# A change to a kernel

A Trainium2 kernel in raw Bass. Each change is traced through the code before it is run; then its result is given, and at the end why.

## The inputs

The reference program's inputs, by name, type and shape:

~~~text
x: float32 [2, 256, 256]
ctx_768: float32 [2, 4096, 192]
mask_BxS_bf1: bool [2, 256]
mask_BxS2_bf1: bool [2, 4096]
L0_xattn_Wq: float32 [256, 256]
L0_xattn_bq: float32 [256]
L0_xattn_Wk: float32 [192, 256]
L0_xattn_bk: float32 [256]
L0_xattn_Wv: float32 [192, 256]
L0_xattn_bv: float32 [256]
L0_xattn_Wo: float32 [256, 256]
L0_xattn_bo: float32 [256]
L0_attn_Uq: float32 [8, 32, 32]
L0_attn_Vq: float32 [8, 32, 32]
L0_attn_bq: float32 [8, 32]
L0_attn_Uk: float32 [8, 32, 32]
L0_attn_Vk: float32 [8, 32, 32]
L0_attn_bk: float32 [8, 32]
L0_attn_Uv: float32 [8, 32, 32]
L0_attn_Vv: float32 [8, 32, 32]
L0_attn_bv: float32 [8, 32]
L0_ffn_gate_w: float32 [16, 256]
L0_ffn_w1: float32 [16, 256, 128]
L0_ffn_w3: float32 [16, 256, 128]
L0_ffn_w2: float32 [16, 128, 256]
L1_xattn_Wq: float32 [256, 128]
L1_xattn_Wk: float32 [192, 128]
L1_xattn_Wv: float32 [192, 256]
L1_xattn_W_film_in: float32 [256, 512]
L1_xattn_b_film_in: float32 [512]
L1_xattn_W_film_out: float32 [256, 512]
L1_xattn_b_film_out: float32 [512]
L1_xattn_g_norm_in: float32 [256]
L1_xattn_b_norm_in: float32 [256]
L1_xattn_g_norm_out: float32 [256]
L1_xattn_b_norm_out: float32 [256]
L1_xattn_g_ffn: float32 [256]
L1_xattn_b_ffn: float32 [256]
L1_xattn_W1: float32 [256, 1024]
L1_xattn_b1: float32 [1024]
L1_xattn_W2: float32 [1024, 256]
L1_xattn_b2: float32 [256]
L1_xattn_log_dt: float32 [256]
L1_xattn_A_re: float32 [256, 64]
L1_xattn_A_im: float32 [256, 64]
L1_xattn_C_re: float32 [256, 64]
L1_xattn_C_im: float32 [256, 64]
L1_xattn_D_skip: float32 [256]
L1_xattn_mod_gate: float32 []
L1_attn_W_Q: float32 [8, 256, 32]
L1_attn_W_K: float32 [8, 256, 32]
L1_attn_W_V: float32 [8, 256, 32]
L1_attn_W_G: float32 [256, 256]
L1_attn_W_O: float32 [256, 256]
L1_attn_gn_weight: float32 [256]
L1_attn_gn_bias: float32 [256]
L1_ffn_W: float32 [32, 256, 256]
L1_ffn_b: float32 [32, 256]
L1_ffn_ids: int32 [8]
L1_ffn_weights: float32 [8]
~~~

## The kernel

This version passes the check below. Parts that the changes do not touch are left out, as marked.

~~~python
import math
import numpy as np
import concourse.bass as bass
from concourse import mybir
F32 = mybir.dt.float32
BF16 = mybir.dt.bfloat16
F32R = mybir.dt.float32r
I32 = mybir.dt.int32
U8 = mybir.dt.uint8
BYTES = {F32: 4, F32R: 4, BF16: 2, I32: 4, U8: 1}
ALU = mybir.AluOpType
ACT = mybir.ActivationFunctionType
AX = mybir.AxisListType
P = 128
# ... lines 15 to 18 left out
S = 256
# ... lines 20 to 22 left out
H0, D0 = 16, 16
# ... lines 24 to 26 left out
NH = NB * H0
NCH = S2 // P
VW = D0 + 1
NSTK = 3
STACK = ((0, 0, 0), (D0, 1, 0), (2 * D0 + 1, 0, 1))
MAX_ROW = 2 * D0
NROW = NSTK * D0 + 1
# ... lines 34 to 36 left out
        self.sem, self.base, self.n = sem, base, 0
    def up(self, ins, by=1):
        self.n += by
        return ins.then_inc(self.sem, by)
    def at(self, n):
        return self.sem, self.base + n
# ... lines 43 to 45 left out
    def do(self, ins, flag=None):
        flag = flag or self.own
# ... lines 48 to 52 left out
    def then(self, ins, flag=None):
# ... lines 54 to 60 left out
    base = ((np.arange(0, width, 2) + 0.4 * width) / (1.4 * width))[:, None]
# ... lines 62 to 73 left out
def build(nc, ins, out):
# ... lines 75 to 78 left out
    def sb(name, shape, dt=F32):
        size = -(-math.prod(shape[1:]) * BYTES[dt] // 32) * 32
        spot[0] += size
        assert spot[0] <= END, (name, spot[0] - END)
        return nc.alloc_sbuf_tensor_at(name, shape, dt, offset=spot[0] - size)
    def phase_begins(at=None):
# ... lines 85 to 91 left out
    def flag(name):
        f = Flag(*idle.pop(0)) if idle else Flag(nc.alloc_semaphore(name), 0)
        flags[-1].append(f)
        return f
# ... lines 96 to 104 left out
    bank = nc.alloc_psum_tensor("bank", [P, 8, 512], F32)
    ident = sb("ident", [P, P])
# ... lines 107 to 115 left out
    x_in, ident_made, identb_made = flag("x_in"), flag("ident_made"), flag("identb_made")
    zeros_made, ones_made = flag("zeros_made"), flag("ones_made")
    ln_var, ln_root, ln_made = flag("ln_var"), flag("ln_root"), flag("ln_made")
    turned, xT_made = flag("turned"), flag("xT_made")
    proj_made, x_added = flag("proj_made"), flag("x_added")
    vec = Steps(dve, flag("vec"))
    gps = Steps(pool, flag("gps"))
    def start_vector():
# ... lines 124 to 126 left out
        identb_made.up(dve.tensor_copy(identb[:, :], ident[:, :]))
    def start_pool():
        gps.then(pool.memset(ident[:, :], 0.0))
        ident_made.up(pool.affine_select(out=ident[:, :], in_=ident[:, :], compare_op=ALU.not_equal, fill=1.0,
# ... lines 131 to 140 left out
    def norm_apply(dst, src):
        dve.wait_ge(*ln_root.at(ln_var.n))
        vec.then(dve.reciprocal(rstd[:, :], rstd[:, :]))
# ... lines 144 to 152 left out
    def turn_tensor(src, banks=(0, 1)):
        for kt in range(2):
            for i in range(NT):
                t = pe.transpose(bank[:, banks[kt], i * P:(i + 1) * P], src(i, kt), ident[:, :])
            turned.up(t)
    def turn_scalar(k, banks=(0, 1)):
        for kt in range(2):
            act.wait_ge(*turned.at(2 * k + kt + 1))
# ... lines 161 to 169 left out
    def add_vector(k, first_bank):
        for i in range(NT):
            dve.wait_ge(*proj_made.at(NT * k + i + 1))
            vec.do(dve.tensor_tensor(x[:, i, :], bank[:, first_bank + i, 0:D], x[:, i, :], ALU.add), x_added)
# ... lines 174 to 196 left out
    def s4_vector():
# ... lines 198 to 225 left out
        rabs_made.up(dve.reciprocal(rabs[:, :], g1[:, :]))
    def s4_tensor():
        pe.wait_ge(*wch_made.at(4))
        for k, src in enumerate(s4_src):
# ... lines 230 to 232 left out
            t = pe.transpose(bank[:, 7, k % 4 * P:(k % 4 + 1) * P], src[:, :, :].rearrange("p t n -> p (t n)"), ident[:, :])
            if k in (3, 5):
                s4_turned.up(t)
    def s4_scalar():
        for k, dst in enumerate(s4_dst):
            if k == 4:
                yield
            act.wait_ge(*s4_turned.at(k // 4 + 1))
            s4T_made.up(act.copy(dst[:, :], bank[:, 7, k % 4 * P:(k % 4 + 1) * P]))
    phase_begins()
    V = sb("V", [P, NB * NCH, H0, VW])
    heads_base = spot[0]
    ks = [sb("ks0", [P, S2], F32R)]
    spot[0] = LATER + 2 * 4 * LB * 32 * 4
    qs = [sb(f"qs{j}", [P, S], F32R) for j in range(3)]
    assert spot[0] <= END - 2 * S2 * 4
    spot[0] = heads_base
    kones_in = [flag(f"kones_in{j}") for j in range(2)]
# ... lines 251 to 257 stand in the diff
    wq = sb("wq", [P, 2, D])
    qf = sb("qf", [P, T])
    qparts = sb("qparts", [P, 2, 2, T], F32R)
    kparts = [sb(f"kparts{j}", [P, 3, 2, BLK], F32R) for j in range(2)]
    w1h, w1l, w2h, w2l = (sb(n, [P, NW], F32R) for n in ("w1h", "w1l", "w2h", "w2l"))
    bkc, bqc = sb("bkc", [P, 2]), sb("bqc", [P, 2])
    bvb = sb("bvb", [P, 1, D])
    cx = [sb(f"cx{j}", [P, BLK // P, DC]) for j in range(2)]
    ch = [sb(f"ch{j}", [P, BLK], F32R) for j in range(2)]
    cl = [sb(f"cl{j}", [P, BLK], F32R) for j in range(2)]
    c2 = [sb(f"c2_{j}", [P, BLK], F32R) for j in range(2)]
    q_stack_d = nc.dram_tensor("q_stack_d", [NH, NROW, S], F32).ap()
# ... lines 270 to 275 left out
    ctx_turned, c_high, c_low, k_made, v_made, kh_done, kl_done, v_copied, v1_made = (flag(n) for n in (
        "ctx_turned", "c_high", "c_low", "k_made", "v_made", "kh_done", "kl_done", "v_copied", "v1_made"))
    pad_made = flag("pad_made")
    HALF_P = P // 2
    FIRST = 11
    WEIGHTS = (("L0_xattn_Wk", 0, D), ("L0_xattn_Wv", D, D), ("L1_xattn_Wk", 2 * D, P))
    def load_key_parts(queue, p, a, q):
        cols = slice(q * 1024, (q + 1) * 1024)
        n = 2 * p + a
        for r0, kp, qp in STACK:
            key_in[p % 2][q].up(queue.dma_start(ks[p % 2][HALF_P * a + r0:HALF_P * a + r0 + D0, cols].bitcast(F32),
                                                k_parts_d[n * D0:(n + 1) * D0, kp, cols]), 16)
    def load_key_ones(queue, j):
        for a in range(2):
            r = HALF_P * a + MAX_ROW
# ... lines 291 to 296 stand in the diff
    def keys_sync():
        def load(n):
            if n >= 2:
                sp.wait_ge(*ctx_turned.at(n - 1))
            ctx_in[n % 2].up(sp.dma_start(cx[n % 2][:, :, :], ctx_d[n]), 16)
        load(0)
        for name, at, n in WEIGHTS:
            w_in_f.up(sp.dma_start(wraw1[:, at:at + n], ins[name][0:P, :]), 16)
        load(1)
        bias_in.up(sp.dma_start(bkc[:, :], ins["L0_xattn_bk"].rearrange("(t p) -> p t", p=P)), 16)
        bias_in.up(sp.dma_start(bvb[:, 0, :], row("L0_xattn_bv").to_broadcast([P, D])), 16)
        x_in.up(sp.dma_start(x[:, :, :], ins["x"].rearrange("b (t p) d -> p (b t) d", p=P)), 16)
        sp.wait_ge(*zeros_made.at(1))
        q_stored.up(sp.dma_start(q_stack_d[:, MAX_ROW, :].rearrange("h (a n) -> h a n", a=2),
                                 zeros[0:NH, :].rearrange("h (a n) -> h a n", a=1).to_broadcast([NH, 2, P])), 16)
# ... lines 312 to 316 left out
        def first_pair(k):
            if k == 0:
                sp.wait_ge(*q_stored.at(16 * (1 + 4 * NSTK)))
# ... lines 320 to 327 left out
        for n in range(NBLK):
# ... lines 329 to 333 left out
            cols = slice(blk * BLK, (blk + 1) * BLK)
# ... lines 335 to 343 left out
    def store_queries(mt):
        sp.wait_ge(*q_split.at(2 * mt + 2))
        for b in range(NB):
            h0 = b * H0 + mt * (P // D0)
            for r0, kp, qp in STACK:
                q_stored.up(sp.dma_start(q_stack_d[h0:h0 + P // D0, r0:r0 + D0, :], qparts[:, mt, qp, b * S:(b + 1) * S].bitcast(F32)), 16)
    def keys_scalar():
# ... lines 351 to 367 left out
        for n in range(NBLK):
# ... lines 369 to 373 left out
                act.wait_ge(*k_made.at(3 * n + m + 1))
                if n >= 2:
                    act.wait_ge(*kparts_out[n % 2].at(48 * (n // 2)))
                if m < 2:
                    kh_done.up(act.activation(kparts[n % 2][:, m, 0, :], bank[:, 2 + m, :], ACT.Identity, bias=bkc[:, m:m + 1]))
                else:
                    kh_done.up(act.copy(kparts[n % 2][:, m, 0, :], bank[:, 2 + m, :]))
            if n in (3, 4):
                act.wait_ge(*turned.at(n - 2))
                xT_made.up(act.copy(xT[:, n - 3, :], bank[:, 7, :]))
# ... lines 384 to 389 stand in the diff
        for b in range(NB):
            v1_made.up(pool.memset(V[:, b * NCH:(b + 1) * NCH, :, D0:VW], 1.0))
    def keys_vector():
        s4 = s4_vector()
        def split_weights():
            dve.wait_ge(*w_high.at(1))
            w_low.up(dve.tensor_tensor(w1l[:, :], wraw1[:, :], w1h[:, :], ALU.subtract))
            dve.wait_ge(*w_high.at(2))
            w_low.up(dve.tensor_tensor(w2l[0:DCM, :], wraw2[0:DCM, :], w2h[0:DCM, :], ALU.subtract))
        def split_turned(n):
            j = n % 2
            dve.wait_ge(*c_high.at(2 * n + 1))
            c_low.up(dve.tensor_tensor(cl[j][:, :], bank[:, 0, :], ch[j][:, :], ALU.subtract))
            dve.wait_ge(*c_high.at(2 * n + 2))
            c_low.up(dve.tensor_tensor(c2[j][DCM:P, :], bank[0:DCM, 1, :], c2[j][0:DCM, :], ALU.subtract))
        def query(mt):
# ... lines 406 to 408 left out
            q_taken.up(dve.tensor_scalar(qf[:, :], bank[:, 7, :], bqc[:, mt:mt + 1], float(D0) ** -0.5, ALU.add, ALU.mult))
# ... lines 410 to 416 left out
        for n in range(NBLK):
# ... lines 418 to 427 left out
            for h in range(2):
                dve.wait_ge(*v_made.at(2 * n + h + 1))
                if n == 0 and h == 0:
                    dve.wait_ge(*v1_made.at(2))
                c0 = n * 4 + 2 * h
                v_copied.up(dve.tensor_tensor(V[:, c0:c0 + 2, :, 0:D0],
                                              bank[:, 5 + h, :].rearrange("p (c h d) -> p c h d", c=2, h=H0),
                                              bvb[:, :, :].rearrange("p a (h d) -> p a h d", h=H0).to_broadcast([P, 2, H0, D0]),
# ... lines 436 to 445 left out
    def keys_tensor():
        s4 = s4_tensor()
        def turn_block(n):
# ... lines 449 to 451 left out
            for c in range(BLK // P):
                pe.transpose(bank[:, 0, c * P:(c + 1) * P], cx[n % 2][:, c, 0:P], ident[:, :])
                t = pe.transpose(bank[0:DCM, 1, c * P:(c + 1) * P], cx[n % 2][:, c, P:DC], ident[:, :])
            ctx_turned.up(t)
        def turn_tokens(kt):
# ... lines 457 to 460 left out
            for i in range(NT):
                t = pe.transpose(bank[:, 7, i * P:(i + 1) * P], xn[:, i, kt * P:(kt + 1) * P], ident[:, :])
            turned.up(t)
# ... lines 464 to 472 left out
        def first_parts(k):
# ... lines 474 to 476 left out
            elif k == 1:
                pe.wait_ge(*w_low.at(1))
            elif k == 2:
                pe.wait_ge(*c_low.at(1))
            elif k == 3:
# ... lines 482 to 488 left out
        for n in range(NBLK):
# ... lines 490 to 496 left out
            for m, at in ((0, 0), (1, P), (2, 2 * D)):
                if n:
                    pe.wait_ge(*kl_done.at(3 * (n - 1) + m + 1))
                for k, (w, c) in enumerate(products):
# ... lines 501 to 506 left out
            for q in range(BLK // P):
# ... lines 508 to 510 left out
                for k, (w, c) in enumerate(products):
                    t = pe.matmul(o, c[:, q * P:(q + 1) * P], w[:, D:2 * D], start=(k == 0), stop=(k == 4))
                if q % 2 == 1:
                    v_made.up(t)
            if n in (2, 3):
                turn_tokens(n - 2)
            if n in (5, 7):
                queries(n // 2 - 2)
            if n in (12, 13):
                next(s4, None)
    run(keys_sync, keys_vector, keys_scalar, keys_pool, keys_tensor)
    phase_ends()
    NP_ = NH // 2
# ... lines 524 to 538 stand in the diff
    assert spot[0] <= LATER, spot[0]
    powers_made, fold_made, pv_zeroed, nmax_zeroed = (flag(n) for n in (
        "powers_made", "fold_made", "pv_zeroed", "nmax_zeroed"))
    max_made, max_read, nmax_made = (flag(n) for n in ("max_made", "max_read", "nmax_made"))
    st_made, p_made, pv_made, oT_copied, den_made, o_done = (flag(n) for n in (
        "st_made", "p_made", "pv_made", "oT_copied", "den_made", "o_done"))
    wo_in, aoc_made, x_biased = flag("wo_in"), flag("aoc_made"), flag("x_biased")
    def steps_of(m, u):
        return [(m, u)] + [(m - 1, "rows")] * (u == 0 and m > 0)
    def ahead(p, j):
# ... lines 549 to 555 stand in the diff
        for j in range(16):
            passing += beside(p, j)
    passing += [(NP_ - 1, "sums")]
    place = {what: at for at, what in enumerate(passing)}
    def powers_pool():
        pool.wait_ge(*rabs_made.at(1))
        def ts(dst, src, a, b):
            gps.then(pool.tensor_scalar(dst, src, a, b, ALU.mult, ALU.add))
        def tt(dst, a, b, op):
            gps.then(pool.tensor_tensor(dst, a, b, op))
        def cmul(outr, outi, ar, ai, br, bi, u, v):
# ... lines 567 to 608 left out
        def extend(pw, m, cur):
            zb = [q[:, :].rearrange("p (q a g) -> p q a g", q=4, a=1).to_broadcast([P, 4, min(m, LA // 4), 32]) for q in zz[cur]]
# ... lines 611 to 625 left out
        x_biased.up(pool.tensor_tensor(x[:, :, :], x[:, :, :], bob[:, :, :].to_broadcast([P, NT, D]), ALU.add))
    def heads_sync():
        def load_queries(p):
            if p >= 3:
                sp.wait_ge(*st_made.at(UNITS * (p - 2)))
            load_pair_queries(sp, p)
        def load_keys(p, q):
            if p >= 2:
                sp.wait_ge(*st_made.at(UNITS * (p - 2) + 8 * (q + 1)))
            for a in range(2):
                load_key_parts(sp, p, a, q)
        for j in range(2):
            sp.wait_ge(*kparts_out[j].at(48 * (NBLK // 2)))
        load_queries(1)
        load_key_ones(sp, 1)
        for q in range(4):
            load_keys(1, q)
        wo_in.up(sp.dma_start(wo[:, :, :], halves("L0_xattn_Wo")), 16)
        wo_in.up(sp.dma_start(bob[:, 0, :], row("L0_xattn_bo").to_broadcast([P, D])), 16)
        for p in range(2, NP_):
            load_queries(p)
# ... lines 647 to 654 stand in the diff
                    pe.wait_ge(*kones_in[p].at(32))
            if u % 4 == 0:
# ... lines 657 to 667 stand in the diff
            pe.wait_ge(*max_read.at(at - 1))
            for qt in range(2):
                t = pe.transpose(bank[:, 2 * (at % 2), qt * P:(qt + 1) * P], nmax[:, qt, :], ident[:, :])
            max_made.up(t)
        def add_quarters(p):
# ... lines 673 to 697 stand in the diff
            pe.wait_ge(*p_made.at(at + 3 + a))
            if g == 0 and a == 0 and p:
                pe.wait_ge(*oT_copied.at(p))
            for c in range(4):
                t = pe.matmul(bank[32 * c:32 * c + VW, 7, a * S:(a + 1) * S], V[:, b * NCH + 4 * g + c, h, :],
                              pT[:, (at + 2 * (c // 2) + a) % 8, c % 2 * S:(c % 2 + 1) * S],
                              start=(g == 0 and a == 0), stop=(g == G - 1 and a == 1))
            pv_made.up(t)
        def pass_on(p, u):
            if u == "rows":
                turn_rows(p)
            else:
                max_step(p, u)
        def weigh_half(step):
            last = step // 2 - 1
# ... lines 713 to 719 stand in the diff
            turned.up(t)
        def project_batch(b):
            pe.wait_ge(*wo_in.at(32))
            pe.wait_ge(*xT_made.at(2 + b + 1))
            if b:
                pe.wait_ge(*x_added.at(2))
            for i in (2 * b, 2 * b + 1):
                for kt in range(2):
                    t = pe.matmul(bank[:, 3, i % 2 * D:(i % 2 + 1) * D], xT[:, kt, i * P:(i + 1) * P], wo[:, kt, :],
                                  start=(kt == 0), stop=(kt == 1))
                proj_made.up(t)
        pe.wait_ge(*fold_made.at(4))
        pe.wait_ge(*pv_zeroed.at(1))
        for at in range(place[1, LEAD - 1] + 1):
# ... lines 734 to 752 stand in the diff
        def exps(p, u):
            at = UNITS * p + u
            act.wait_ge(*st_made.at(at + 1))
            if at >= 8:
                act.wait_ge(*pv_made.at(2 * (at // 4 - 2) + 1 + at % 2))
            p_made.up(act.activation(pT[:, at % 8, :], bank[:, 4 + at % 3, :], ACT.Exp))
        def sum_out(p):
            act.wait_ge(*pv_made.at(16 * (p + 1)))
            if p:
                act.wait_ge(*max_made.at(place[p - 1, "sums"] + 1))
            oT_copied.up(act.copy(oT[:, :], bank[:, 7, :]))
        for p in range(NP_):
            for u in range(UNITS):
                exps(p, u)
                if u == 3 and p:
                    sum_out(p - 1)
        sum_out(NP_ - 1)
        act.wait_ge(*turned.at(4))
        xT_made.up(act.copy(xT[:, :, S:2 * S], bank[:, 1, :].rearrange("p (k n) -> p k n", k=2)))
    def heads_vector():
        def max_step(p, u):
            at, c, qt = place[p, u], u // 2, u % 2
            dve.wait_ge(*max_made.at(at + 1))
            b0 = 2 * (at % 2)
            max_read.up(dve.tensor_reduce(rmax[p % 2][:, :, qt, c], bank[:, b0:b0 + 2, :], AX.X, ALU.max))
            if u == 15:
# ... lines 779 to 807 stand in the diff
                xT_made.up(dve.tensor_copy(xT[:, :, 0:S], bank[:, 1, :].rearrange("p (k n) -> p k n", k=2)))
                dve.wait_ge(*x_biased.at(1))
            dve.wait_ge(*proj_made.at(2 * b + 2))
            for i in (2 * b, 2 * b + 1):
                vec.do(dve.tensor_tensor(x[:, i, :], bank[:, 3, i % 2 * D:(i % 2 + 1) * D], x[:, i, :], ALU.add), x_added)
# ... lines 813 to 832 stand in the diff
    phase_ends()
    HA, DA = 8, 32
    NU = 2 * NT
    phase_begins()
    m8, mrow = sb("m8", [P, NB * S2 // P], U8), sb("mrow", [P, NB * S2 // P])
    wv1, wv2 = sb("wv1", [P, D]), sb("wv2", [DCM, D])
    film = sb("film", [P, 2, 2, 2 * D])
    wvT = sb("wvT", [P, 2, DC])
    wvf1, wvf2 = sb("wvf1", [P, 2, 2 * D]), sb("wvf2", [DCM, 2, 2 * D])
    wvf_d = nc.dram_tensor("wvf_d", [DC, 2, 2 * D], F32).ap()
# ... lines 843 to 855 left out
    def load_expert(e):
        for k, w in enumerate((ins["L0_ffn_w1"], ins["L0_ffn_w3"])):
# ... lines 858 to 870 left out
    FILM_ROWS = (slice(0, P), slice(P, DC))
    def film_products(n, first_bank, halves=(0, 1)):
        pe.wait_ge(*film_w_in.at(32))
        pe.wait_ge(*wvT_made.at(1))
        rows = FILM_ROWS[n]
        for k in halves:
            for kt in range(2):
                t = pe.matmul(bank[0:rows.stop - rows.start, first_bank + k, :], wvT[:, kt, rows], film[:, k, kt, :],
# ... lines 879 to 899 left out
        flag(n) for n in ("mA_zero", "pick_made", "sA_scored", "mA_made", "mA_turned", "mT_made", "sT_made", "pA_made",
                          "oA_made", "oA_divided", "oA_turned", "xA_added"))
    def low_sync():
# ... lines 903 to 905 left out
        for k, c in enumerate("qk"):
            lowb_in.up(sp.dma_start(lowb[:, k, :], ins["L0_attn_b" + c].rearrange("(m h) d -> (h d) m", m=2)), 16)
        lowb_in.up(sp.dma_start(lowbv[:, 0, :], ins["L0_attn_bv"].rearrange("h d -> (h d)").rearrange("(a n) -> a n", a=1)
                                .to_broadcast([P, D])), 16)
# ... lines 910 to 913 left out
        for k, n in enumerate(("in", "out")):
# ... lines 915 to 919 left out
    def low_pool():
# ... lines 921 to 926 left out
        x_biased.up(pool.tensor_tensor(x[:, :, :], x[:, :, :], lowbv[:, :, :].to_broadcast([P, NT, D]), ALU.add))
        for e in range(WB):
            expert_low(e)
    def low_tensor():
# ... lines 931 to 933 left out
        for k, c in enumerate("qkv"):
            pe.wait_ge(*U_turned.at(k + 1))
            for m in range(2):
                for h in range(4):
                    r = slice(h * DA, (h + 1) * DA)
# ... lines 939 to 942 left out
        for m in range(2):
            pe.wait_ge(*xT_made.at(5 + m))
            for k in range(2):
                for h in range(4):
                    r = slice(h * DA, (h + 1) * DA)
                    t = pe.matmul(bank[r, 4 + 2 * m + k, :], lowW[r, k, m, :], xT[r, m, :], start=True, stop=True)
                low_up.up(t)
        for i in range(NT):
            for m in range(2):
                for h in range(4):
                    r, at = slice(h * DA, (h + 1) * DA), (2 * i + m) * DA
# ... lines 954 to 956 left out
        def scores(i):
            b0 = 0 if i else 4
            if i == 0:
                for m in range(2):
                    pe.wait_ge(*qk_made[m].at(2))
            elif i == 1:
                pe.wait_ge(*vA_made.at(1))
            else:
                pe.wait_ge(*mA_made.at(i))
            for m in range(2):
                for h in range(4):
                    r = slice(h * DA, (h + 1) * DA)
                    t = pe.matmul(bank[:, b0 + h, m * S:(m + 1) * S], qk["q"][r, m, i * P:(i + 1) * P],
                                  qk["k"][r, m, i // 2 * S:(i // 2 + 1) * S], start=True, stop=True)
            sA_scored.up(t)
        def turn_maxima(b, at):
            pe.wait_ge(*mA_made.at(2 * b + 2))
            for i in range(2):
                t = pe.transpose(bank[:, at, i * P:(i + 1) * P], mA[:, 2 * b + i, :], ident[:, :])
            mA_turned.up(t)
        def key_scores(u):
# ... lines 978 to 983 left out
            q = slice(b * S, (b + 1) * S)
            for kc in range(2):
                for h in (h0, h0 + 1):
                    r = slice(h * DA, (h + 1) * DA)
                    pe.matmul(bank[:, 4 + h, kc * S:(kc + 1) * S], qk["k"][r, m, b * S + kc * P:b * S + (kc + 1) * P],
                              qk["q"][r, m, q], start=True, stop=False)
                for h in (h0, h0 + 1):
                    r = slice(h * DA, (h + 1) * DA)
                    t = pe.matmul(bank[:, 4 + h, kc * S:(kc + 1) * S], pick[r, m, :], mT[r, q], start=False, stop=True)
            sT_made.up(t)
        def weigh(b, m):
# ... lines 995 to 1000 left out
            for kc in range(2):
                for to, row in ((m, 0), (2 + m, 1)):
                    for h in range(4):
                        r = slice(h * DA, (h + 1) * DA)
# ... lines 1005 to 1007 left out
        def turn_out(b):
            pe.wait_ge(*oA_divided.at(4 * b + 4))
            for i in range(2):
                for m in range(2):
                    t = pe.transpose(bank[:, 0, (2 * i + m) * P:(2 * i + m + 1) * P], oA[:, m, i * P:(i + 1) * P], ident[:, :])
            oA_turned.up(t)
        scores(0)
        scores(1)
# ... lines 1016 to 1018 left out
        for kt in range(2):
            pe.transpose(bank[:, 5, kt * DC:kt * DC + P], wv1[:, kt * P:(kt + 1) * P], ident[:, :])
            pe.transpose(bank[:, 5, kt * DC + P:(kt + 1) * DC], wv2[:, kt * P:(kt + 1) * P], ident[0:DCM, 0:DCM])
            t = pe.transpose(bank[:, 5, 2 * DC + kt * NE:2 * DC + (kt + 1) * NE], gwr[:, kt * P:(kt + 1) * P], ident[0:NE, 0:NE])
        wv_turned.up(t)
        turn_maxima(0, 4)
        scores(2)
# ... lines 1026 to 1028 left out
        scores(3)
# ... lines 1030 to 1086 left out
    def low_vector():
# ... lines 1088 to 1093 left out
        vec.then(dve.tensor_reduce(pick2[:, :], ident[:, :].rearrange("p (h r) -> p r h", h=4)[:, 0:2, :], AX.X, ALU.add))
        pick_made.up(dve.tensor_copy(pick[:, :, :], pick2[:, :].rearrange("p (m a) -> p m a", a=1).to_broadcast([P, 2, P])))
# ... lines 1096 to 1098 left out
        for k, c in enumerate("qk"):
# ... lines 1100 to 1107 left out
        def divide(b):
            for m in range(2):
                dve.wait_ge(*oA_made.at(2 * b + m + 1))
                if b and m == 0:
                    dve.wait_ge(*oA_turned.at(b))
                oA_divided.up(dve.reciprocal(rA[:, m, :], bank[:, 2 + m, 0:S]))
                dve.wait_ge(*oA_divided.at(4 * b + 2 * m + 1))
                oA_divided.up(dve.tensor_tensor(oA[:, m, :], bank[:, m, 0:S], rA[:, m, :], ALU.mult))
# ... lines 1116 to 1123 left out
        for b in range(2):
            divide(b)
# ... lines 1126 to 1155 left out
    def moe_tensor():
# ... lines 1157 to 1166 left out
        def up(e):
            b0 = 2 * (e % 3)
            pe.wait_ge(*wh_split.at(2 * e + 1))
            pe.wait_ge(*wl_split.at(2 * e + 1))
            if e >= 3:
                pe.wait_ge(*hid_done.at(e - 2))
            for k in range(2):
                for n, (wp, xp) in enumerate(PRODUCTS):
                    for kt in range(2):
                        t = pe.matmul(bank[:, b0 + k, :], w13p[e % WB][:, wp, k, kt, :], xTp[:, xp, kt, :],
                                      start=(n == 0 and kt == 0), stop=(n == 2 and kt == 1))
            gu_made.up(t)
        def down(e):
# ... lines 1180 to 1183 left out
            for i in range(NT):
                if i % 2 == 0 and e:
                    pe.wait_ge(*y_added.at(NT * (e - 1) + i + 2))
                for n, (hp, wp) in enumerate(PRODUCTS):
# ... lines 1188 to 1204 left out
    def moe_scalar():
# ... lines 1206 to 1210 left out
        for kt in range(2):
            act.wait_ge(*turned.at(2 * 3 + kt + 1))
# ... lines 1213 to 1236 left out
    def moe_vector():
# ... lines 1238 to 1247 left out
        vec.then(dve.reciprocal(den[:, :], den[:, :]))
# ... lines 1249 to 1260 left out
        vec.do(dve.reciprocal(den[:, :], den[:, :]))
# ... lines 1262 to 1325 left out
    total = [sb("total0", [P, S2])]
# ... lines 1327 to 1338 left out
    def load_keys1(b, h, k):
        cols = slice(k * 1024, (k + 1) * 1024)
        r = slice(b * P + h * D1, b * P + (h + 1) * D1)
        for s, part in enumerate((0, 1, 0)):
# ... lines 1343 to 1346 left out
    def kernel_sixteenth(at, k_bank):
        for i in range(4 * at, 4 * at + 4):
            hs, g = slice(i // 32 * NSTATE, (i // 32 + 1) * NSTATE), i % 32
# ... lines 1350 to 1359 left out
    def prep_sync():
# ... lines 1361 to 1363 left out
        for k, n in enumerate(("g_norm_in", "b_norm_in")):
            norm_in_in.up(sp.dma_start(norm_in[:, k, :], row("L1_xattn_" + n).to_broadcast([P, D])), 16)
# ... lines 1366 to 1369 left out
        for k, a in enumerate((xt_, xh_)):
            x_kept.up(sp.dma_start(xkeep_d[k], a[:, :, :]), 16)
    def prep_pool():
# ... lines 1373 to 1375 left out
        wq3_made.up(pool.tensor_scalar(wq3[:, :, :, :], wq1[:, :, :].rearrange("p k (h a d) -> p (k h) a d", h=H1, a=1)
                                       .to_broadcast([P, 2 * H1, 3, D1]), 1.0, 0.0, ALU.mult, ALU.add))
# ... lines 1378 to 1380 left out
        xh_made1.up(pool.tensor_tensor(xh_[:, :, :], xh_[:, :, :], norm_in[:, 0:1, :].to_broadcast([P, NT, D]), ALU.mult))
        pool.wait_ge(*xh_made1.at(1))
        xh_made1.up(pool.tensor_tensor(xh_[:, :, :], xh_[:, :, :], norm_in[:, 1:2, :].to_broadcast([P, NT, D]), ALU.add))
# ... lines 1384 to 1397 left out
    def query_low(h):
        low = slice(2 * D1, MASK_ROW)
# ... lines 1400 to 1434 left out
    total += [sb(f"total{i}", [P, S2]) for i in (1, 2)]
# ... lines 1436 to 1448 left out
    def home(t):
        return total[t // H1 % 3] if t % H1 == 0 else work[(3 * (t // H1) + t % H1 - 1) % 3]
# ... lines 1451 to 1454 left out
    def pieces_of(s, k):
        return ([("cut", s - 2, k)] * (2 <= s <= NTL) + [("new", s + 1, k)] * (s + 1 < NTL)
                + [("cut", LAST, k - 1)] * (s == NTL and k > 0))
    order = [("new", 0, k) for k in range(4)]
# ... lines 1459 to 1462 left out
    nth = {what: at for at, what in enumerate(order)}
    quads = {}
    for grp in range(NGRP - 1):
# ... lines 1466 to 1469 left out
        for n, (s, k) in enumerate(spots):
            quads[4 * s + k] = (grp, n)
    K_BANK, K_TURN = 7, 5
    def best_sync():
# ... lines 1474 to 1485 left out
        for at in range(NCN):
# ... lines 1487 to 1489 left out
        at = NCN
        for s in range(6, NTL + 1):
# ... lines 1492 to 1499 left out
            if s == NTL:
# ... lines 1501 to 1503 left out
                for k, n in enumerate(("in", "out")):
                    film_in.up(sp.dma_start(gb[:, k, :], row("L1_xattn_b_film_" + n).to_broadcast([P, 2 * D])), 16)
                for k, n in enumerate(NAMES):
                    vecs_in.up(sp.dma_start(vecs[:, k, :], row("L1_xattn_" + n).to_broadcast([P, D])), 16)
# ... lines 1508 to 1516 left out
        film_in.up(sp.dma_start(mgate[:, :], ins["L1_xattn_mod_gate"].rearrange("(a n) -> a n", a=1).to_broadcast([P, 1])), 16)
# ... lines 1518 to 1523 left out
        for k, n in enumerate(("g_ffn", "b_ffn")):
# ... lines 1525 to 1527 left out
    def best_tensor():
        def piece(what, t, k):
            b, qt, h = t // 8, t // H1 % 2, t % H1
            at = nth[what, t, k]
            q = slice(qt * P, (qt + 1) * P)
            b0 = 2 * (at % 3)
            if what == "new" and t < H1 and k == 0:
                pe.wait_ge(*q1_low.at(t + 1))
            if what == "new":
# ... lines 1537 to 1541 left out
            for c in range(2):
                keys = slice((2 * k + c) * 512, (2 * k + c + 1) * 512)
                m = pe.matmul(bank[:, b0 + c, :], qs1[0:NROW1, b * H1 + h, q], K1s[h][0:NROW1, keys],
                              start=True, stop=(what == "new"))
                if what == "cut":
# ... lines 1547 to 1554 left out
        def turn_quad(grp, n):
# ... lines 1556 to 1563 left out
            for c in range(4):
                k0 = (4 * n + c) * P
                m = pe.transpose(bank[:, 6, c * P:(c + 1) * P], total[grp % 3][:, k0:k0 + P], ident[:, :])
# ... lines 1567 to 1580 left out
        piece("new", 0, 0)
        piece("new", 0, 1)
        query_product(2)
        pe.wait_ge(*q1_low.at(2))
        piece("new", 0, 2)
        piece("new", 0, 3)
        query_product(3)
        pe.wait_ge(*powers_made.at(1))
        for g in range(4 * (NTL + 1)):
            s, k = g // 4, g % 4
            for what in pieces_of(s, k):
                piece(*what)
# ... lines 1593 to 1614 left out
        for i in range(NT):
            pe.wait_ge(*c0_copied.at(i + 1))
            for k, (lo, n) in enumerate(((0, P), (P, DCM))):
                m = pe.transpose(bank[0:n, 4 + k, i * P:(i + 1) * P], c0[:, i, lo:lo + n], ident[:, :])
                if i == NT - 1:
                    c0_turned.up(m)
    def best_scalar():
        def copy_scores(t, k):
            at = nth["new", t, k]
# ... lines 1624 to 1643 left out
        def mark_below(t, k, n):
# ... lines 1645 to 1647 left out
            part = slice(k * 1024, (k + n) * 1024)
# ... lines 1649 to 1675 left out
        for s in range(NTL + 1):
            for k in range(4):
                for what, t, piece in pieces_of(s, k):
                    if what == "new":
# ... lines 1680 to 1706 left out
        for k, n in enumerate((P, DCM)):
            act.wait_ge(*c0_turned.at(k + 1))
            c0T_made.up(act.copy(c0T[k][:, :], bank[0:n, 4 + k, :]))
    def best_vector():
        def candidates(t, k):
            dve.wait_ge(*s_taken.at(nth["new", t, k] + 1))
# ... lines 1713 to 1753 left out
        def add_late(t, k):
            part = slice(k * 1024, (k + 1) * 1024)
# ... lines 1756 to 1760 left out
            late_added.up(dve.tensor_tensor(total[(NGRP - 1) % 3][:, part], total[(NGRP - 1) % 3][:, part], home(t)[:, part], ALU.add))
# ... lines 1762 to 1792 left out
    def best_pool():
        for j in range(2):
            steep_usual.up(pool.memset(steep[:, j:j + 1], -STEEP))
        for t in range(LATE):
# ... lines 1797 to 1800 left out
            acc = total[t // H1 % 3]
            for k in range(4):
                part = slice(k * 1024, (k + 1) * 1024)
# ... lines 1804 to 1825 left out
    def ret_load_sync():
        ids_in.up(sp.dma_start(ids[:, :], row("L1_ffn_ids")), 16)
        ids_in.up(sp.dma_start(wts[:, :], row("L1_ffn_weights").to_broadcast([P, KA])), 16)
# ... lines 1829 to 1833 left out
        for k in range(KA):
# ... lines 1835 to 1837 left out
            wsel_in.up(sp.dma_start(bsel[:, k, :], ins["L1_ffn_b"][bass.ds(a, 1), :].to_broadcast([P, D])), 16)
# ... lines 1839 to 1842 left out
        for k, n in enumerate(("weight", "bias")):
            ret_in.up(sp.dma_start(gnv[:, k, :], row("L1_attn_gn_" + n).to_broadcast([P, D])), 16)
# ... lines 1845 to 1874 left out
    VEC = {n: vecs[:, k, :] for k, n in enumerate(NAMES)}
# ... lines 1876 to 1926 left out
        def up(m):
            if m >= 2:
                pe.wait_ge(*ffh_made.at(m - 1))
            for kt in range(2):
                t = pe.matmul(bank[:, 2 + m % 2, :], W1g[:, kt, m * P:(m + 1) * P], xT[:, kt, :], start=(kt == 0), stop=(kt == 1))
            ff_up.up(t)
# ... lines 1933 to 1953 left out
    def film_vector():
# ... lines 1955 to 1975 left out
        for ft in range(2):
            kb = [Kf[:, c, ft:ft + 1, :].to_broadcast([P, NB, D]) for c in range(2)]
# ... lines 1978 to 2015 left out
        vec.then(dve.tensor_tensor(xh[:, :, :], xh[:, :, :], vecs[:, g_out:g_out + 1, :].to_broadcast([P, NT, D]), ALU.mult))
# ... lines 2017 to 2050 left out
    def ret_pool():
        for k, (c, m) in enumerate(ROTATED):
            pool.wait_ge(*rot_crossed.at(k + 1))
            rot_done.up(pool.tensor_tensor(qkr[c][:, m, :], qkr[c][:, m, :], rsh[k % 2][:, :], ALU.add))
        for b in range(NB):
            pool.wait_ge(*g_done.at(b + 1))
            for k, dst in enumerate((gnw, gnb)):
                gn_made.up(pool.tensor_tensor(dst[:, 2 * b:2 * b + 2, :], gr[:, 2 * b:2 * b + 2, :],
                                              gnv[:, k:k + 1, :].to_broadcast([P, 2, D]), ALU.mult))
                pool.wait_ge(*gn_made.at(2 * b + k + 1))
    def ret_tensor():
        for kt in range(2):
            for ot in range(2):
                t = pe.transpose(bank[:, 4 + kt, ot * P:(ot + 1) * P], wmix[:, ot, kt * P:(kt + 1) * P], ident[:, :])
# ... lines 2065 to 2069 left out
        for k, (c, m) in enumerate(ROTATED):
# ... lines 2071 to 2081 left out
        def scores(n):
            b, m = n // 2, n % 2
            if n:
                pe.wait_ge(*r_masked.at(n))
            for lo, w, at in ((0, 2 * P, 0), (P, P, 2 * P)):
                for h in range(4):
                    r = slice(h * DR, (h + 1) * DR)
                    t = pe.matmul(bank[:, h, at:at + w], qkr["K"][r, m, b * S + lo:b * S + lo + P],
                                  qkr["Q"][r, m, b * S + lo:b * S + lo + w], start=True, stop=True)
            r_scored.up(t)
        def weigh(n):
# ... lines 2093 to 2096 left out
            for lo, kt, c in ((0, 0, slice(0, 2)), (P, 1, slice(2, 3))):
                for h in range(4):
                    cols = slice((4 * m + h) * DR, (4 * m + h + 1) * DR)
# ... lines 2100 to 2102 left out
        def turn_back(n):
            b, m = n // 2, n % 2
            pe.wait_ge(*yT_copied.at(n + 1))
            for qt in range(2):
                t = pe.matmul(bank[:, 6 + b, qt * D + m * P:qt * D + (m + 1) * P], yT[n % 2][:, qt * P:(qt + 1) * P], centre[:, :],
                              start=True, stop=True)
            y_turned.up(t)
        def turn_batch(src, b, to_bank, done):
            for kt in range(2):
                for t_ in range(2):
                    t = pe.transpose(bank[:, to_bank, (2 * kt + t_) * P:(2 * kt + t_ + 1) * P], src(2 * b + t_, kt), ident[:, :])
            done.up(t)
        def project_batch(w, b, done):
            for i in (2 * b, 2 * b + 1):
                for kt in range(2):
                    t = pe.matmul(bank[:, 4 + i, 0:D], xT[:, kt, i * P:(i + 1) * P], w[:, kt, :], start=(kt == 0), stop=(kt == 1))
                done.up(t)
        pe.wait_ge(*rot_done.at(2))
        scores(0)
# ... lines 2122 to 2125 left out
        for n in range(NQD):
            if n + 1 < NQD:
                scores(n + 1)
# ... lines 2129 to 2137 left out
        for b in range(NB):
            pe.wait_ge(*yr_made.at(b + 1))
            turn_batch(lambda i, kt: flat(yr, i)[:, kt * P:(kt + 1) * P], b, b, yr_turned)
            pe.wait_ge(*yrT_made.at(b + 1))
            project_batch(wr_["O"], b, o_made)
        for b in range(NB):
            pe.wait_ge(*n_made.at(2 * b + 2))
            turn_batch(tokens_of(xn), b, 2 + b, xn_turned)
            pe.wait_ge(*xnT_made.at(b + 1))
            project_batch(wmT, b, a_made)
# ... lines 2148 to 2191 left out
    def ret_vector():
        norm_vector(xn, x)
        vec.then(dve.tensor_reduce(blocks[:, :], ident[:, :].rearrange("p (h r) -> p h r", r=DR), AX.X, ALU.add))
        centred.up(dve.scalar_tensor_tensor(centre[:, :].rearrange("p (h r) -> p h r", r=DR),
                                            blocks[:, :].rearrange("p (h a) -> p h a", a=1).to_broadcast([P, P // DR, DR]), -1.0 / DR,
                                            ident[:, :].rearrange("p (h r) -> p h r", r=DR), ALU.mult, ALU.add))
        for k, (c, m) in enumerate(ROTATED):
            dve.wait_ge(*rot_made.at(k + 1))
            ctab, stab = (rtab[:, 2 * (c == "K") + half, m:m + 1, :].to_broadcast([P, NB, S]) for half in range(2))
# ... lines 2201 to 2207 left out
        for n in range(NQD):
# ... lines 2209 to 2211 left out
            r_masked.up(dve.tensor_tensor(sR[n % 2][:, :, :, :].rearrange("p h c q -> p h (c q)"), bank[:, 0:4, 0:3 * P],
                                          rmask[:, :, :].rearrange("p (a c) q -> p a (c q)", a=1).to_broadcast([P, 4, 3 * P]),
                                          ALU.mult))
        def per_head(a, b):
            return a[:, 2 * b:2 * b + 2, :].rearrange("p t (h a) -> p (t h) a", a=1).to_broadcast([P, 2 * HR, DR])
        for b in range(NB):
# ... lines 2218 to 2226 left out
            vec.then(dve.reciprocal(v2, v2))
            vec.then(dve.tensor_tensor(y3, y3, per_head(gv, b), ALU.mult))
            vec.then(dve.tensor_tensor(y2, y2, gnb[:, 2 * b:2 * b + 2, :], ALU.add), yr_made)
        for b in range(NB):
# ... lines 2231 to 2243 left out
            vec.then(dve.reciprocal(rstd[:, 2 * b:2 * b + 2], rstd[:, 2 * b:2 * b + 2]))
# ... lines 2245 to 2275 left out
~~~

## The check

Each version is built for the chip and then run in the instruction-level simulator with its race detector on. The run must end, and the outputs must be finite and agree with the reference within bounds. A version can fail by a data race, a semaphore race, a deadlock, NaN or inf, wrong values, a read of memory that it has not written, or a refusal by the build. The simulator fills memory that was never written with NaN and refuses most reads of bytes that still belong to an earlier tile.

## Change 1, to the kernel above

~~~diff
--- before.py
+++ after.py
@@ -251,7 +251,7 @@
     key_in = [[flag(f"key_in{j}{q}") for q in range(4)] for j in range(2)]
     query_in = [flag(f"query_in{j}") for j in range(3)]
     kparts_out = [flag(f"kparts_out{j}") for j in range(2)]
-    q_stored = flag("q_stored")
+    q_stored, rows_zeroed = flag("q_stored"), flag("rows_zeroed")
     phase_begins()
     NW = 2 * D + P
     wraw1, wraw2 = sb("wraw1", [P, NW]), sb("wraw2", [P, NW])
@@ -291,6 +291,8 @@
             kones_in[j].up(queue.dma_start(ks[j][r:r + 1, :].rearrange("p (a n) -> p a n", a=8).bitcast(F32),
                                            ones[0:1, :].rearrange("p (a n) -> p a n", a=1).to_broadcast([1, 8, 512])), 16)
     def load_pair_queries(queue, p):
+        if p < 3:
+            queue.wait_ge(*rows_zeroed.at(p + 1))
         for a in range(2):
             query_in[p % 3].up(queue.dma_start(qs[p % 3][HALF_P * a:HALF_P * a + NROW, :].bitcast(F32),
                                                q_stack_d[2 * p + a]), 16)
@@ -384,6 +386,8 @@
             if n in (12, 13):
                 next(s4, None)
     def keys_pool():
+        for q in qs:
+            rows_zeroed.up(pool.memset(q[HALF_P // 2:HALF_P, :].bitcast(F32), 0.0))
         pool.wait_ge(*ident_made.at(1))
         pad_made.up(pool.memset(w2l[DCM:P, :].bitcast(F32), 0.0))
         pool.wait_ge(*pad_made.at(1))
@@ -524,15 +528,17 @@
     G = 8
     UNITS = 32
     LEAD = 5
+    TURN0, TURN1 = 1, 12
+    PB = NP_ // 2
     spot[0] += S2 * 4
     ks.append(sb("ks1", [P, S2], F32R))
     pT = sb("pT", [P, 8, 2 * S])
     rmax = [sb(f"rmax{j}", [P, 2, 2, 8]) for j in range(2)]
     nmax = sb("nmax", [P, 2, P])
-    sums = sb("sums", [P, NP_, 4, VW])
+    sums = sb("sums", [P, NP_ - 1, P])
     wo, bob = sb("wo", [P, 2, D]), sb("bob", [P, 1, D])
     oT = sb("oT", [P, 2 * S])
-    fold = sb("fold", [P, VW])
+    fold = sb("fold", [P, 32])
     rden = sb("rden", [P, NP_, 4])
     s1, s2 = (sb(n, [P, 4, LA // 4, 32]) for n in ("s1", "s2"))
     aoc = s1[:, :, :, :].rearrange("p i a g -> p i (a g)")
@@ -549,7 +555,8 @@
         m, u = p + 1 + (j + LEAD) // 16, (j + LEAD) % 16
         return steps_of(m, u) if m < NP_ else [(NP_ - 1, "rows")] * (m == NP_ and u == 0)
     def beside(p, j):
-        return ahead(p, j) + [(p - 1, "sums")] * (j == 4 and p > 0)
+        out = ahead(p, j) + [(p - 1, "sums")] * (j == 4 and p > 0)
+        return out + [(j // TURN1, "turned")] * (p == NP_ - 1 and j in (TURN0, TURN1))
     passing = [what for u in range(16) for what in steps_of(0, u)]
     passing += [what for u in range(LEAD) for what in steps_of(1, u)]
     for p in range(NP_):
@@ -647,8 +654,8 @@
             for q in range(4):
                 load_keys(p, q)
     def heads_tensor():
-        def max_step(p, u):
-            at, c, qt = place[p, u], u // 2, u % 2
+        def max_waits(p, u):
+            at, c = place[p, u], u // 2
             if u == 0:
                 pe.wait_ge(*query_in[p % 3].at(32 * (p // 3 + 1)))
                 if p < 2:
@@ -657,11 +664,15 @@
                 pe.wait_ge(*key_in[p % 2][c // 2].at(96 * (p // 2 + 1)))
             if at >= 2:
                 pe.wait_ge(*max_read.at(at - 1))
-            for a in range(2):
-                rows = slice(HALF_P * a, HALF_P * a + NROW)
-                t = pe.matmul(bank[:, 2 * (at % 2) + a, :], qs[p % 3][rows, qt * P:(qt + 1) * P],
-                              ks[p % 2][rows, c * 512:(c + 1) * 512], start=True, stop=True)
-            max_made.up(t)
+        def max_half(p, u, a):
+            at, c, qt = place[p, u], u // 2, u % 2
+            rows = slice(HALF_P * a, HALF_P * a + NROW)
+            return pe.matmul(bank[:, 2 * (at % 2) + a, :], qs[p % 3][rows, qt * P:(qt + 1) * P],
+                             ks[p % 2][rows, c * 512:(c + 1) * 512], start=True, stop=True)
+        def max_step(p, u):
+            max_waits(p, u)
+            max_half(p, u, 0)
+            max_made.up(max_half(p, u, 1))
         def turn_rows(p):
             at = place[p, "rows"]
             pe.wait_ge(*nmax_made.at(p + 1))
@@ -673,25 +684,49 @@
             at = place[p, "sums"]
             pe.wait_ge(*oT_copied.at(p + 1))
             pe.wait_ge(*max_read.at(at - 1))
-            for a in range(2):
-                for qt in range(2):
-                    t = pe.matmul(bank[:, 2 * (at % 2), (2 * a + qt) * 32:(2 * a + qt) * 32 + VW],
-                                  oT[:, a * S + qt * P:a * S + (qt + 1) * P], fold[:, :], start=True, stop=True)
+            for c in range(4):
+                t = pe.matmul(bank[32 * c:32 * c + 32, 2 * (at % 2), 0:P], fold[:, :], oT[:, c * P:(c + 1) * P],
+                              start=True, stop=True)
             max_made.up(t)
-        def scores(p, j):
-            at = UNITS * p + 2 * j
+        def add_last():
+            at = place[NP_ - 1, "sums"]
+            pe.wait_ge(*oT_copied.at(NP_))
+            pe.wait_ge(*max_read.at(at - 1))
+            for c in range(4):
+                t = pe.matmul(bank[:, 2 * (at % 2), c * 32:(c + 1) * 32], oT[:, c * P:(c + 1) * P], fold[:, :],
+                              start=True, stop=True)
+            max_made.up(t)
+        def turn_sums(b):
+            at = place[b, "turned"]
+            pe.wait_ge(*max_read.at(at))
+            if b:
+                pe.wait_ge(*x_added.at(2))
+            for i, p in enumerate(range(b * PB, min((b + 1) * PB, NP_ - 1))):
+                t = pe.transpose(bank[:, 2 * (at % 2) + i // 4, i % 4 * P:(i % 4 + 1) * P], sums[:, p, :], ident[:, :])
+            max_made.up(t)
+        def score(p, j, a, c):
+            at = UNITS * p + 2 * j + a
+            if c == 0 and at >= 3:
+                pe.wait_ge(*p_made.at(at - 2))
+            k0 = (2 * j + c) * P
+            rows = slice(HALF_P * a, HALF_P * a + NROW)
+            t = pe.matmul(bank[:, 4 + at % 3, c * S:(c + 1) * S], ks[p % 2][rows, k0:k0 + P],
+                          qs[p % 3][rows, :], start=True, stop=True)
+            if c:
+                st_made.up(t)
+        def scores(p, j, beside):
             if j == 0:
                 pe.wait_ge(*max_read.at(place[p, "rows"] + 1))
-            if at >= 2:
-                pe.wait_ge(*p_made.at(at - 1))
-            for c in range(2):
-                k0 = (2 * j + c) * P
-                for a in range(2):
-                    rows = slice(HALF_P * a, HALF_P * a + NROW)
-                    t = pe.matmul(bank[:, 4 + (at + a) % 3, c * S:(c + 1) * S], ks[p % 2][rows, k0:k0 + P],
-                                  qs[p % 3][rows, :], start=True, stop=True)
-                    if c:
-                        st_made.up(t)
+            if beside:
+                max_waits(*beside)
+            score(p, j, 0, 0)
+            if beside:
+                max_half(*beside, 1)
+            score(p, j, 0, 1)
+            score(p, j, 1, 0)
+            if beside:
+                max_made.up(max_half(*beside, 0))
+            score(p, j, 1, 1)
         def weigh(p, g, a):
             at = UNITS * p + 4 * g
             b, h = p // (H0 // 2), 2 * p % H0 + a
@@ -713,7 +748,8 @@
             if last >= 0:
                 weigh(last // G, last % G, step % 2)
         def turn_batch(b):
-            pe.wait_ge(*aoc_made.at(2 * b + 2))
+            pe.wait_ge(*aoc_made.at(2 * b + 1 if b == 0 else 3))
+            pe.wait_ge(*max_read.at(place[0, "turned"] + 1 if b == 0 else place[NP_ - 1, "sums"] + 1))
             for kt in range(2):
                 for qt in range(2):
                     t = pe.transpose(bank[:, 1, (2 * kt + qt) * P:(2 * kt + qt + 1) * P], aoc[:, 2 * b + qt, kt * P:(kt + 1) * P], ident[:, :])
@@ -734,19 +770,25 @@
             pass_on(*passing[at])
         for p in range(NP_):
             for j in range(16):
-                scores(p, j)
-                for what in ahead(p, j):
-                    pass_on(*what)
+                new = ahead(p, j)
+                step = new[0] if new and new[0][1] != "rows" else None
+                scores(p, j, step)
+                for what in new:
+                    if what != step:
+                        pass_on(*what)
                 if j == 4 and p:
                     add_quarters(p - 1)
                 weigh_half(16 * p + j)
-                if p == NP_ - 1 and j == 6:
-                    turn_batch(0)
-                if p == NP_ - 1 and j == 9:
-                    project_batch(0)
+                if p == NP_ - 1:
+                    if j in (TURN0, TURN1):
+                        turn_sums(j // TURN1)
+                    if j == 6:
+                        turn_batch(0)
+                    if j == 9:
+                        project_batch(0)
         for step in range(16 * NP_, 16 * NP_ + 2):
             weigh_half(step)
-        add_quarters(NP_ - 1)
+        add_last()
         turn_batch(1)
         project_batch(1)
     def heads_scalar():
@@ -779,29 +821,39 @@
                 dve.wait_ge(*max_read.at(at + 1))
                 nmax_made.up(dve.tensor_reduce(nmax[:, :, :].rearrange("p t (a m) -> p a t m", a=2)[:, :, :, MAX_ROW],
                                                rmax[p % 2][:, :, :, :], AX.X, ALU.max, negate=True))
-        def copy_rows(p):
+        def add_rows(p):
             at = place[p, "rows"]
+            rows = slice(0, HALF_P + MAX_ROW + 1)
             dve.wait_ge(*max_made.at(at + 1))
-            for a in range(2):
-                r = HALF_P * a + MAX_ROW
-                t = dve.tensor_copy(qs[p % 3][r:r + 1, :], bank[r:r + 1, 2 * (at % 2), 0:S])
-            max_read.up(t)
+            max_read.up(dve.tensor_tensor(qs[p % 3][rows, :], bank[rows, 2 * (at % 2), 0:S], qs[p % 3][rows, :], ALU.add))
         def take_sums(p):
             at = place[p, "sums"]
             dve.wait_ge(*max_made.at(at + 1))
-            max_read.up(dve.tensor_copy(sums[:, p, :, :], bank[:, 2 * (at % 2), 0:P].rearrange("p (n k) -> p n k", n=4)[:, :, 0:VW]))
-        def divide(b):
-            pairs = slice(b * H0 // 2, (b + 1) * H0 // 2)
-            dve.wait_ge(*max_read.at(place[pairs.stop - 1, "sums"] + 1))
+            max_read.up(dve.tensor_copy(sums[:, p, :], bank[:, 2 * (at % 2), 0:P]))
+        def divide(total, p0, p1, read):
+            den_made.up(dve.reciprocal(rden[:, p0:p1, :], total[:, :, :, D0]))
+            dve.wait_ge(*den_made.at(den_made.n))
+            for qt in range(2):
+                t = dve.tensor_tensor(
+                    aoc[:, 2 * (p0 // PB) + qt, :].rearrange("p (h a d) -> p h a d", h=PB, a=2)[:, p0 % PB:p0 % PB + p1 - p0],
+                    total[:, :, qt:4:2, 0:D0],
+                    rden[:, p0:p1, qt:4:2].rearrange("p h (a d) -> p h a d", d=1).to_broadcast([P, p1 - p0, 2, D0]), ALU.mult)
+                if qt == 0:
+                    aoc_made.up(t)
+                else:
+                    read.up(t)
+        def divide_turned(b):
+            at = place[b, "turned"]
+            p0, p1 = b * PB, min((b + 1) * PB, NP_ - 1)
             if b == 0:
                 dve.wait_ge(*powers_made.at(1))
-            den_made.up(dve.reciprocal(rden[:, pairs, :], sums[:, pairs, :, D0]))
-            dve.wait_ge(*den_made.at(b + 1))
-            for qt in range(2):
-                aoc_made.up(dve.tensor_tensor(
-                    aoc[:, 2 * b + qt, :].rearrange("p (h a d) -> p h a d", h=H0 // 2, a=2),
-                    sums[:, pairs, qt:4:2, 0:D0],
-                    rden[:, pairs, qt:4:2].rearrange("p h (a d) -> p h a d", d=1).to_broadcast([P, H0 // 2, 2, D0]), ALU.mult))
+            dve.wait_ge(*max_made.at(at + 1))
+            total = bank[:, 2 * (at % 2):2 * (at % 2) + 2, :].rearrange("p b (n c k) -> p (b n) c k", n=4, c=4)
+            divide(total[:, 0:p1 - p0], p0, p1, max_read)
+        def divide_last():
+            at = place[NP_ - 1, "sums"]
+            dve.wait_ge(*max_made.at(at + 1))
+            divide(bank[:, 2 * (at % 2), 0:P].rearrange("p (n c k) -> p n c k", n=1, c=4), NP_ - 1, NP_, max_read)
         def add_batch(b):
             if b == 0:
                 dve.wait_ge(*turned.at(3))
@@ -813,20 +865,21 @@
         nmax_zeroed.up(dve.memset(nmax[:, :, :], 0.0))
         pv_zeroed.up(dve.memset(bank[:, 7, :], 0.0))
         for q in range(4):
-            fold_made.up(dve.tensor_copy(fold[32 * q:32 * q + 32, :], ident[0:32, 0:VW]))
+            fold_made.up(dve.tensor_copy(fold[32 * q:32 * q + 32, :], ident[0:32, 0:32]))
         dve.wait_ge(*nmax_zeroed.at(1))
         for p, u in passing:
             if u == "rows":
-                copy_rows(p)
-            elif u == "sums":
-                if p == NP_ - 2:
-                    divide(0)
+                add_rows(p)
+            elif u == "turned":
+                divide_turned(p)
+            elif u == "sums" and p < NP_ - 1:
                 take_sums(p)
                 if p == NP_ - 2:
                     add_batch(0)
+            elif u == "sums":
+                divide_last()
             else:
                 max_step(p, u)
-        divide(1)
         add_batch(1)
     run(heads_sync, powers_pool, heads_vector, heads_scalar, heads_tensor)
     phase_ends()
~~~

### Trace

1. The hunks, in order.
- Flags: adds `rows_zeroed`.
- `load_pair_queries`: waits `rows_zeroed.at(p + 1)` for p < 3.
- `keys_pool`: zeroes partitions 32:64 of the three `qs`.
- Buffers: `sums` becomes `[P, NP_ - 1, P]`, `fold` becomes `[P, 32]`; `TURN0, TURN1 = 1, 12`.
- `beside`: adds entries `(0, "turned")` and `(1, "turned")` to `passing`.
- `max_step` on TensorE splits into `max_waits` and `max_half`.
- `add_quarters` swaps its operands; `add_last` and `turn_sums` are new (banks 0 to 3); `scores` is reordered around the `max_half` calls (banks 4 to 6).
- `turn_batch`: new waits on `aoc_made` and `max_read`.
- Tensor loop: calls the new pieces.
- Vector: `add_rows` replaces `copy_rows`; `divide` reads PSUM.
- `fold` copy widens; vector loop dispatch changes.

2. Sizes. `b, h = p // (H0 // 2)` with two batches gives `NP_` = 16, `PB` = 8. `NROW` = 49, `MAX_ROW` = 32. `sums` grows from 16·68·4 = 4352 to 15·128·4 = 7680 bytes, `fold` from 96 (padded) to 128: 3360 bytes more against `assert spot[0] <= LATER`. `LATER` is defined in lines left out, so the total cannot be formed.

3. Does `add_rows` read unwritten bytes? `rows = slice(0, 97)`. The query loads write partitions 0:49 and 64:113. The memsets write 32:64, so 49:64 is covered. The bank rows come from a full 128-partition transpose of `nmax`, zeroed by `nmax_zeroed` except at columns 32 and 96. Row 32 of `q_stack_d` is stored from `zeros`, so each reload restores zero in rows 32 and 96 and the add equals the old copy; other rows gain 0. The load waits `rows_zeroed.at(p + 1)`, which orders memset before load on rows 32:49. TensorE waits `query_in`, then VectorE waits `max_made`, so the chain covers the read. One PSUM input, start partition 0: legal operands. Pair 0's load is issued in lines left out.

4. Positions. Pair 0 takes 0 to 15; `steps_of(1, 0)` gives (1,0) = 16 and (0,"rows") = 17; (1,1) to (1,4) take 18 to 21. Each p from 1 to 13 adds 18 entries. For p = 0 there are 17 (no sums). For p = 14: j = 0..10 give (15, 5..15) plus (13,"sums"), j = 11 gives (15,"rows"), j = 12..15 give nothing: 13 entries. Let R be the place of (15,"rows"): 22 + 17 + 13·18 + 13 − 1 = 285. For p = 15, `ahead` is empty (m = 16, u = 5.., then m = 17). So (0,"turned") = 286 at j = 1, (14,"sums") = 287 at j = 4, (1,"turned") = 288 at j = 12, (15,"sums") = 289. Each entry raises `max_made` once and `max_read` once (in `divide`, `read.up(t)` at qt = 1), so the counts match the places.

5. `score` and banks 4 to 6. Unit `at` uses bank `4 + at % 3` and waits `p_made.at(at - 2)`, the Exp of unit at − 3, the bank's last user. For at = 3: bank 4, wait 1, Exp of unit 0. `st_made` rises in order a = 0, then a = 1. Row tiles: the Trainium skill, page "PSUM — Partial Sum Buffer", says different row tiles must not write one bank at once. Head 0 (rows 0:49) and head 1 (rows 64:113) write different banks in scores and in `max_half`. A bank changing row tile between units is ordered by the `p_made` wait. `max_made.up(max_half(*beside, 0))` sits on the later half; the Trainium skill, page "TensorE: Matmul & The Clock Gate", says matmuls end in program order, so it covers a = 1 as well. No conflict arises here.

6. Does hoisting `max_waits` deadlock? At j = 11, `new` = [(m,0), (m−1,"rows")]; step (m,0) runs inside `scores`, then the rows: same order as `passing`. Its waits `max_read.at(at - 1)` depend only on earlier TensorE entries. `query_in` for pair p + 2 needs `st_made.at(UNITS * p)`, long met. `key_in` for pair p + 2, quarter 0, needs `st_made` = 32p + 8, reached at j = 3. Quarter 1 is needed at u = 4, j = 15, and needs 32p + 16. Quarter 2 is needed in the next pair. All are met before the hoisted wait.

7. `turn_sums(0)`, at = 286, banks 0 and 1. It waits `max_read.at(286)`: entries through 285 read, so sums 0 to 7 are written and banks 0 and 1 are free. `add_quarters` output is bank[32c + k, t] = Σq oT[32q + k, cP + t]; the transpose gives [t, 32c + k], matching `(n c k)` with c = 2a + qt and the denominator at k = 16. `divide_turned(0)` gives `aoc_made` 1 and `max_read` 287. `add_quarters(14)`, at = 287, writes bank 2 after `max_read.at(286)`; bank 2 was last read at 285. `turn_batch(0)` waits `aoc_made` 1 and `max_read` 287, then writes bank 1, whose reads are finished.

8. Bank 3 and `turn_sums(1)`. At = 288, banks 0 and 1, pairs 8 to 14: i = 0..3 in bank 0, i = 4..6 in bank 1. It waits `max_read.at(288)`, the copy of sums 14. Bank 1 holds `turn_batch(0)`'s output, read by VectorE in `add_batch(0)` before its adds. `project_batch(0)` waits `xT_made.at(3)` at j = 9, which is that copy, so bank 1 is free. `x_added.at(2)` is met by `add_batch(0)`, which VectorE runs after `take_sums(14)`, needing no TensorE work past j = 9. `divide_turned(1)` reads `total[:, 0:7]`, only fresh columns. It gives `aoc_made` 2 and `max_read` 289.

9. `add_last`, at = 289, bank 2. It waits `oT_copied.at(16)` and `max_read.at(288)`: bank 2's last reader, `take_sums(14)`, is entry 287. All 128 columns are written, 4 × 32. `sum_out(15)` waits `max_made.at(288)`, after `add_quarters(14)` read `oT`. `divide_last` writes `aoc[:, 2 + qt]` at h = 7:8, gives `aoc_made` 3 and `max_read` 290. `turn_batch(1)` waits 3 and 290. These imply the earlier increments, since counts of 3 and 290 need every one; bank 1's reads in `divide_turned(1)` are included. `project_batch(1)` writes bank 3 after `x_added.at(2)`. Closed by those waits.

10. Wider `fold`. Columns 17:32 now sum `oT` rows 32q + 17 to 32q + 31. The contraction already read all 128 rows. Bank 7 is zeroed by `pv_zeroed`, and `weigh` writes only `VW` rows, so these rows stay 0 and the extra columns are finite and unused. The same-engine read of `rden` waits `den_made.at(den_made.n)`, values 1, 2, 3. Each divide writes disjoint `rden` rows.

11. The memsets' neighbours. They open `keys_pool` with no wait. `qs` sits above `LATER`. `spot[0] = heads_base` puts the keys-phase buffers lower, and their total is not formable. The three memsets write different tiles, 32 partitions from partition 32, fp32 in SBUF: legal for GpSimd. One open point: `add_rows` writes `qs` rows 0:97 while TensorE may read `qs`. Readers of pair p's buffer are its max steps, complete through `nmax_made`, and its `scores`, the first of which, `scores(p, 0)`, waits `max_read.at(place[p, "rows"] + 1)`. The reload at p + 3 waits `st_made`, later still.

12. Weighing. No traced wait fails, the counts agree, and the layouts match. The unprovable points are the 3360 extra bytes under `LATER` and the builder's view of an F32R input and output in `add_rows`; the printed code already uses F32R tiles both ways on VectorE (`cl`, `ch`). The riskiest new access is `turn_sums(1)` writing bank 1, closed by `pe.wait_ge(*max_read.at(at))` and `pe.wait_ge(*x_added.at(2))`. The forecast is a pass.

Verdict before the run: it passes the check (chance of passing: 66 in 100).

### Result

The version failed with a data race.

~~~text
RaceCondition: Serialization hazard (Pool instruction with Q7 core 2 writing SBUF partitions 32-47 then Pool instruction with Q7 core 0 writing SBUF partitions 32-47): the earlier instruction is Pool instruction #7 and engine Pool is only synchronized with Pool instructions through #5 when the current instruction issues; two Q7 cores both reading, or both writing, the same 16 SBUF partitions at the same time can corrupt data and hang the Pool engine (seen on trn2 hardware). Make the Pool engine wait for the earlier instruction's completion before it issues the current one.
Earlier instruction:
I-61 :  PL TensorScalarAffineSelect out=[dt.float32@ident_49_set:[[128, 128], [1, 128]]] in=[R[Pool_val_1065353216_62], dt.float32@ident_49_set:[[128, 128], [1, 128]]] base=0 pattern=[[-1, 128]] channel_multiplier=1 compare_op=AluOpType.not_equal fill_value=nan  update:S[ident_made]++1
Current instruction:
I-861 :  PL Memset out=[dt.float32@qs0_98_set+8192:[[256, 32], [1, 256]]] mode=Const constant=0  update:S[rows_zeroed]++1
~~~

## Trying a fix

The message names two Pool instructions writing SBUF partitions 32-47: the `affine_select` on all of `ident` (Pool instruction #7), where Q7 core 2 holds them, then the `memset` of `qs0`. In `q[HALF_P // 2:HALF_P, :]` the operand starts at partition 32, and cores are counted from there, so core 0 writes 32-47. Pool is synchronized only through #5. The change put these memsets ahead of `pool.wait_ge(*ident_made.at(1))`, the printed wait that covers #7; step 11 noted the missing wait but called the access legal. A repair must put that wait before the first memset. Moving the wait up does so for all three. The same slip against the full-partition `V` memsets is closed by the later `pad_made` wait, because `pad_made` belongs to an instruction issued after them.

~~~diff
--- before.py
+++ after.py
@@ -387,7 +387,7 @@
                 next(s4, None)
     def keys_pool():
+        pool.wait_ge(*ident_made.at(1))
         for q in qs:
             rows_zeroed.up(pool.memset(q[HALF_P // 2:HALF_P, :].bitcast(F32), 0.0))
-        pool.wait_ge(*ident_made.at(1))
         pad_made.up(pool.memset(w2l[DCM:P, :].bitcast(F32), 0.0))
         pool.wait_ge(*pad_made.at(1))
~~~

All three memsets now follow the completion of #7, and they share one core mapping. The `w2l` memset likely starts at partition 64, so it touches none of their partitions. The wait adds no cycle: `ident_made` comes from Pool itself, and no space changes. The remaining risks are a left-out Pool write after `affine_select` and a fault in the heads phase that this early stop hid, so a pass is likely but not certain. Chance of passing: 80 in 100.

The patched version passed the check.

The pass confirms that the moved wait orders the memsets behind `affine_select`, at real completion; the patched version was not run on a chip. The patch cures the fault and keeps the zeroing, giving up only the memsets' overlap with that instruction. The forecast's start at partition 64 rests on a left-out `DCM`, though `c2[j][DCM:P, :]` paired with `bank[0:DCM, 1, :]` fits it. The try's "must" is too strong: by the message's rule a memset that starts at partition 0 would also leave partitions 32-47 to core 2, though that was not run. No hunk of the change was tested alone.

## Why change 1 failed

The deciding rule comes from the message: two Q7 cores must not both write, or both read, the same 16 partitions at once, even in different tensors. The Trainium skill, page "GPSIMD Engine Reference", agrees that consecutive Pool instructions are no barrier between cores. Before the change, `keys_pool` opened with the `ident_made` wait, which held its writes behind `affine_select`. The message reports corruption and Pool hangs on trn2; no chip run shows it here.

The trace in hindsight. Step 11 reached the place and left it: "They open `keys_pool` with no wait", then "The three memsets write different tiles, 32 partitions from partition 32, fp32 in SBUF: legal for GpSimd." It checked the operands but not the earlier Pool instructions. The printed code showed one: `ident_made.up(pool.affine_select(...))` in `start_pool`, with `pool.wait_ge(*ident_made.at(1))` directly below the new lines. That wait guards a memset of `w2l[DCM:P, :]`, which does not name `ident`, and `pool.wait_ge(*pad_made.at(1))` follows before the `V` memsets. Both waits sit where the partition range changes.

The counts hold on recount: places 285 to 289, growth 3328 + 32 = 3360 bytes. Step 12 carried the gap on: its list of "unprovable points" leaves out the Pool hazard, "The riskiest new access is `turn_sums(1)` writing bank 1" names the wrong access, and its forecast of a pass was false.

To carry over. When a GpSimd instruction is added or moved in raw Bass, check the Pool instructions before and after it: where the start partitions differ and both write, or both read, overlapping partitions, a completion wait or an explicit drain must lie between them even if the tensors differ. A new line placed above an existing same-engine wait loses that wait's protection.
